# A change to a kernel

A Trainium2 kernel in raw Bass. Each change is traced through the code before it is run; then its result is given, and at the end why.

## The inputs

The reference program's inputs, by name, type and shape:

~~~text
L0_attn_x: float32 [4, 1024, 128]
L0_attn_log_A_diag: float32 [128, 16]
L0_attn_B_w: float32 [16, 128]
L0_attn_C_w: float32 [128, 16]
L0_attn_D_vec: float32 [128]
L0_ffn_ln1_w: float32 [128]
L0_ffn_ln1_b: float32 [128]
L0_ffn_ln2_w: float32 [128]
L0_ffn_ln2_b: float32 [128]
L0_ffn_conv_w: float32 [128, 1, 3]
L0_ffn_attn_w: float32 [128, 384]
L0_ffn_proj_w: float32 [128, 128]
L0_ffn_router_w: float32 [128, 4]
L0_ffn_expert_wv: float32 [4, 128, 1024]
L0_ffn_expert_proj: float32 [4, 512, 128]
~~~

## The kernel

This version passes the check below. Parts that the changes do not touch are left out, as marked.

~~~python
from contextlib import ExitStack
import numpy as np
import concourse.bass as bass
# ... lines 4 to 9 stand in the diff
P = 128
NB = 4
T = 1024
D = 128
S = 16
CH = 8
G = D * S // P
NH = 16
HD = 8
HG = 4
KT = T // P
NE = 4
# ... lines 22 to 27 stand in the diff
VC = 9
VW = 32
C_IDENT, C_MASKQ, C_MASKK = 0, P, 2 * P
C_COS, C_SIN = 3 * P, 3 * P + T
C_DS = C_SIN + T
C_DD = C_DS + S
# ... lines 34 to 40 stand in the diff
    c[:, C_IDENT:C_IDENT + P] = np.eye(P)
    c[:, C_MASKQ:C_MASKQ + P] = np.where(n[None, :] > n[:, None], MASKED, 0.0)
    c[:, C_MASKK:C_MASKK + P] = np.where(n[:, None] > n[None, :], MASKED, 0.0)
    inv = (1.0 / 10000.0 ** (np.arange(0, HD, 2, dtype=np.float32) / HD)).astype(np.float32)
# ... lines 45 to 48 left out
    c[:, C_DS:C_DS + S] = (n % S)[:, None] == np.arange(S)[None, :]
    c[:, C_DD:C_DD + 8] = (n // S)[:, None] == np.arange(8)[None, :]
    j = n // S
    r = np.arange(CH)
# ... lines 53 to 58 stand in the diff
        self.eng, self.sem, self.base, self.n = eng, sem, 0, 0
    def done(self, ins):
        ins.then_inc(self.sem, 1)
        self.n += 1
    def sync(self):
        self.eng.wait_ge(self.sem, self.base + self.n)
    def link(self, ins):
        self.done(ins)
        self.sync()
# ... lines 68 to 86 left out
def place(n, heads, i):
    at = heads.index(i)
    per = 4 if n == 128 else 2 if n == 256 else 1
    return at // per, (at % per) * n
def layer_kernel(nc, const, x, log_a, b_w, c_w, d_vec, ln1_w, ln1_b, ln2_w, ln2_b, conv_w,
                 attn_w, proj_w, router_w, expert_wv, expert_proj, out):
    ctx = ExitStack()
    with ctx:
        def sb(name, shape, dt=F32):
            return ctx.enter_context(nc.sbuf_tensor(name, shape, dt))
        def sem(name):
# ... lines 98 to 103 stand in the diff
        mask_k = sb("mask_k", [P, P], BF16)
        w_qkv = sb("w_qkv", [P, 3 * D])
        w_rot = sb("w_rot", [P, 2 * D])
        w_proj = sb("w_proj", [P, D])
        w_router = sb("w_router", [P, NE])
        vecs = sb("vecs", [P, 8])
        x1 = sb("x1", [P, NB, CH, D])
        v_all = sb("v_all", [P, NB, KT, NH, VC])
        o_all = sb("o_all", [P, NB, KT, D])
# ... lines 113 to 124 stand in the diff
                return t
        ra = Region()
        cos = ra("cos", [P, T])
        sin = ra("sin", [P, T])
# ... lines 129 to 164 left out
        rb = Region()
# ... lines 166 to 169 left out
        oT = [rb(f"oT{n}", [P, 512]) for n in range(2)]
        mx = [rb(f"mx{n}", [P, 4, KT]) for n in range(2)]
        mxb = [rb(f"mxb{n}", [P, 4, 4]) for n in range(2)]
        m_neg = rb("m_neg", [32, P])
# ... lines 174 to 190 stand in the diff
        scc = [rc(f"scc{u}", [P, 4, CH]) for u in range(2)]
# ... lines 192 to 202 stand in the diff
        s_weights = sem("weights_loaded")
        s_experts = sem("experts_loaded")
        s_set_act = sem("setup_act")
        s_set_dve = sem("setup_dve")
# ... lines 207 to 252 left out
        s_on = sem("half_normalised")
# ... lines 254 to 258 left out
        s_acc = [sem(f"acc_started{u}") for u in range(2)]
        s_varc = [sem(f"variance2_ready{u}") for u in range(2)]
        s_sdc = [sem(f"deviation2_ready{u}") for u in range(2)]
        s_zz = [sem(f"zz_ready{u}") for u in range(2)]
        s_zt = [sem(f"zz_transposed{u}") for u in range(2)]
# ... lines 264 to 287 stand in the diff
                (cst[:, :], const[:, 0:C_COS]), (small[:, :], const[:, C_DS:C_ALL]),
                (lg_d[:, :], log_a), (cw_d[:, :], c_w),
                (lg_g[:, :], log_a.rearrange("(g e) s -> g (e s)", e=8)),
                (cw_g[:, :], c_w.rearrange("(g e) s -> g (e s)", e=8)),
                (bw_s[:, :], b_w), (dv[:, :], d_vec.rearrange("(d o) -> d o", o=1)),
            ):
                sp.dma_start(dst, src).then_inc(s_params, 16)
            for u in range(2):
                sp.dma_start(xt[u][:, :, :], x_v[u]).then_inc(s_x[u], 16)
            for dst, src in (
# ... lines 298 to 303 left out
                (vecs[:, 3:4], ln2_b.rearrange("(d o) -> d o", o=1)),
                (vecs[:, 4:7], conv_w.rearrange("c o k -> c (o k)")),
            ):
                sp.dma_start(dst, src).then_inc(s_weights, 16)
# ... lines 308 to 313 stand in the diff
                        for j, s, credit in ((0, s_cast1, 0), (1, s_cast2, 0), (2, s_cast3, CAST3_CREDIT)):
                            sp.wait_ge(s[k], 2 * i + u + 1 + credit)
                            dst = dram[2 * i + u].rearrange("h j d t -> j h d t")[j]
                            sp.dma_start(dst, part[k][j][:, :]
                                         ).then_inc(s_stored[k], 16)
            for k in range(2):
                sp.wait_ge(s_stored[k], 16 * 3 * NB + STORED_CREDIT)
            sp.wait_ge(s_clear, 2)
            def stage(b, g):
                q_g = q_parts[b].rearrange("h j d t -> (j d) h t")[:, 4 * g:4 * g + 4, :]
                k_g = k_parts[b].rearrange("h j d t -> (j d) h t")[:, 4 * g:4 * g + 4, :]
                for i in range(3):
                    sp.dma_start(qs[g][24 * i:24 * i + 24, :, :], q_g).then_inc(s_stage[g], 16)
                    for j in range(3):
                        at = 24 * i + 8 * j
                        sp.dma_start(ks[g][at:at + 8, :, :], k_g[8 * i:8 * i + 8]).then_inc(s_stage[g], 16)
                sp.dma_start(qs[g][96:99, :, :], zero3[:, :].unsqueeze(1).broadcast_to([3, 4, T])
                             ).then_inc(s_stage[g], 16)
            def max_rows(n, g):
                sp.wait_ge(s_mp, n + 1)
                for j in range(3):
                    sp.dma_start(qs[g][96 + j:97 + j, :, :], m_part[j][:, :]).then_inc(s_mrow, 16)
            for g in range(HG):
# ... lines 337 to 344 stand in the diff
                    max_rows(g - 1, g - 1)
                if g >= 2:
                    sp.wait_ge(s_es, NEU * (g - 1))
                    stage(1, g - 2)
            with sp.Fori(1, NB - 1) as b:
                for g in range(HG):
                    max_rows(4 * b + g - 1, (g + 3) % 4)
                    sp.wait_ge(s_es, NEU * (4 * b + g - 1))
                    stage(b + 1 if g >= 2 else b, (g + 2) % 4)
            for g in range(HG):
                n = 4 * (NB - 1) + g
                max_rows(n - 1, (g + 3) % 4)
                if g < 2:
# ... lines 358 to 363 stand in the diff
                    sp.dma_start(out_v[2 * i + u], zz[u][:, :, :]).then_inc(s_out[u], 16)
            for u in range(2):
                sp.wait_ge(s_out[u], 32 + OUT_CREDIT)
        @block.tensor
        def _(pe):
            mm = nc.tensor.matmul
            def tp(out_, in_, k=P):
                return nc.tensor.transpose(out_, in_, ident[0:k, 0:k])
            pe.sem_inc(s_mr, MR_CREDIT)
            pe.sem_inc(s_ex, EX_CREDIT)
            for u in range(2):
# ... lines 375 to 382 stand in the diff
            tp(ps[:, 1, 0:P], a_rep[:, :, :].rearrange("d j s -> d (j s)"))
            tp(ps[:, 1, P:2 * P], c_rep[:, :, :].rearrange("d j s -> d (j s)"))
            tp(ps[:, 2, 0:G], lg_g[:, :], G)
            tp(ps[:, 2, G:2 * G], cw_g[:, :], G).then_inc(s_set_pe, 1)
# ... lines 387 to 452 left out
            def max_unit(n, b, g, idx):
# ... lines 454 to 457 left out
                pe.wait_ge(s_mr, NMU * n + idx - 1 + MR_CREDIT)
# ... lines 459 to 469 left out
            def exp_unit(n, g, idx):
# ... lines 471 to 474 left out
                pe.wait_ge(s_ex, NEU * n + idx - 1 + EX_CREDIT)
                diag = q0 == P * j
                for h in heads:
                    bank, col = place(nq, heads, h)
                    first = col == 0
# ... lines 480 to 488 left out
            def weigh(n, par, idx):
# ... lines 490 to 494 left out
                pe.wait_ge(s_ex, NEU * n + idx + 1 + EX_CREDIT)
# ... lines 496 to 500 left out
            def turn_max(n, par):
                pe.wait_ge(s_mg, n + 1)
                tp(ps[0:32, MISC, 0:P], mx[par][:, :, :].rearrange("p h t -> p (h t)")).then_inc(s_mt, 1)
# ... lines 504 to 508 left out
            def step(mn, mb, mg, en, eg, first_exp=False, last_exp=False):
# ... lines 510 to 516 left out
                for k in range(NEU):
# ... lines 518 to 521 left out
                    if k == 2 and not first_exp:
                        pe.wait_ge(s_on, 2 * en - 1)
                        turn_out(en - 1, 1)
                    if k == 5:
                        if not first_exp:
                            pe.wait_ge(s_on, 2 * en)
# ... lines 528 to 552 left out
            step(None, None, None, 4 * NB - 2, 2)
            step(None, None, None, 4 * NB - 1, 3, last_exp=True)
            pe.wait_ge(s_on, 2 * 4 * NB - 1)
            turn_out(4 * NB - 1, 1)
# ... lines 557 to 564 stand in the diff
                        last = tp(ps[:, 4 * u + t // 4, (t % 4) * P:(t % 4 + 1) * P], o_in[u][:, t, :])
                    last.then_inc(s_otr[u], 1)
                for u in range(2):
                    pe.wait_ge(s_oca[u], i + 1)
                    for r in range(CH):
                        last = mm(ps[:, 4 * u + 2 + r // 4, (r % 4) * P:(r % 4 + 1) * P],
                                  ocT[u][:, :, r], w_proj[:, :], start=(r % 4 == 0), stop=True,
                                  skip_group_check=True)
                    last.then_inc(s_pj[u], 1)
                for u in range(2):
                    pe.wait_ge(s_zz[u], i + 1)
# ... lines 576 to 578 left out
                for u in range(2):
                    pe.wait_ge(s_h2[u], i + 1)
                    for r in range(CH):
                        last = mm(ps[:, 4 * u + 2, r * NE:(r + 1) * NE], h2T[u][:, r, :], w_router[:, :],
# ... lines 583 to 615 stand in the diff
            for k in range(2):
                act.sem_inc(s_stored[k], STORED_CREDIT)
            act.sem_inc(s_pv, PV_CREDIT)
            act.sem_inc(s_ot, OT_CREDIT)
            act.wait_ge(s_params, 16 * 8)
            A(lg_d[:, :], lg_d[:, :], ACT.Exp)
            A(lg_g[:, :], lg_g[:, :], ACT.Exp).then_inc(s_set_act, 1)
            act.wait_ge(s_set_dve, 2)
            A(pu[:, :], aT[:, :], ACT.Exp, scale=small[:, C_PU - C_DS:C_PU - C_DS + 1])
            for r in range(CH):
                at = C_PI - C_DS + r
# ... lines 627 to 631 left out
            with act.Fori(0, 2) as i:
# ... lines 633 to 636 left out
                for m in range(2):
                    for u in range(2):
                        act.wait_ge(s_var[u], 2 * i + m + 1)
                        src = mv[u][:, :, 1] if m == 0 else sc[u][:, 3, :]
                        A(sc[u][:, 4 * m, :], src, ACT.Sqrt, bias=eps_t[:, 0:1]).then_inc(s_sd[u], 1)
# ... lines 642 to 649 left out
                for k in range(2):
                    for u in range(2):
# ... lines 652 to 654 left out
                        A(part[k][0][:, :], tq[k][:, :], ACT.Copy).then_inc(s_cast1[k], 1)
                        act.wait_ge(s_rest1[k], m + 1)
                        A(part[k][1][:, :], tr[k][:, :], ACT.Copy).then_inc(s_cast2[k], 1)
# ... lines 658 to 663 left out
            def negate_max(n, first=False):
# ... lines 665 to 667 left out
                A(m_neg[:, :], ps[0:32, 5, 0:P], ACT.Copy, scale=-1.0).then_inc(s_mn, 1)
            def copy_out(n, half):
# ... lines 670 to 672 left out
                A(oT[half][:, :], ps[:, 4, :], ACT.Copy).then_inc(s_oc, 1)
            def exps(n, max_n):
                for k, (half, j, q0, nq, heads) in enumerate(EXPU):
# ... lines 676 to 679 left out
                    if nq == 384:
                        src = ps[:, pair:pair + 2, 0:nq]
                        dst = pT[k % 4][:, 0:w].rearrange("p (h q) -> p h q", h=2)
                    else:
                        src = banks(pair, 2)[:, 0:w]
                        dst = pT[k % 4][:, 0:w]
                    A(dst, src, ACT.Exp, scale=SCALE).then_inc(s_ex, 1)
# ... lines 687 to 699 left out
            with act.Fori(0, 2) as i:
                for u in range(2):
                    act.wait_ge(s_otr[u], i + 1 + OTR_CREDIT)
# ... lines 703 to 721 stand in the diff
            V = nc.vector
            chain = Chain(dve, s_dve)
            for k in range(2):
                dve.sem_inc(s_cast3[k], CAST3_CREDIT)
            def merge_halves(to, stats, tmp):
                m0, m1, v0, v1 = (stats[:, :, c] for c in (1, 4, 2, 5))
                V.tensor_tensor(tmp[:, 0, :], m0, m1, ALU.add)
                V.tensor_tensor(tmp[:, 1, :], m0, m1, ALU.subtract)
                chain.link(V.tensor_tensor(tmp[:, 2, :], v0, v1, ALU.add))
                V.tensor_scalar(to[:, :, 0], tmp[:, 0, :], 0.5, None, ALU.mult)
                chain.link(V.scalar_tensor_tensor(out=tmp[:, 3, :], in0=tmp[:, 1, :], scalar=0.25,
                                                  in1=tmp[:, 1, :], op0=ALU.mult, op1=ALU.mult))
                return V.scalar_tensor_tensor(out=to[:, :, 1], in0=tmp[:, 2, :], scalar=1.0 / D,
                                              in1=tmp[:, 3, :], op0=ALU.mult, op1=ALU.add)
            V.memset(eps_t[:, :], EPS)
            V.memset(b_pad[:, :], 0.0)
# ... lines 738 to 743 stand in the diff
            V.tensor_copy(mask_k[:, :], cst[:, C_MASKK:C_MASKK + P])
            V.tensor_scalar(diag_d[:, :], ident, dv[:, 0:1], None, ALU.mult)
            V.tensor_copy(c_rep[:, :, :], cw_d[:, :].unsqueeze(1).broadcast_to([P, CH, S]))
# ... lines 747 to 750 left out
            V.tensor_tensor(diag_d[:, :], diag_d[:, :], ident, ALU.add).then_inc(s_set_dve, 1)
# ... lines 752 to 767 left out
            for r in range(CH):
                at = C_CM - C_DS + r
# ... lines 770 to 775 left out
            base = chain.n
            with dve.Fori(0, 2) as i:
# ... lines 778 to 791 left out
                for u in range(2):
# ... lines 793 to 796 left out
                    merge_halves(mv[u], st[u], hv[u]).then_inc(s_var[u], 1)
                for u in range(2):
# ... lines 799 to 808 left out
                    V.reciprocal(sc[u][:, 5, :], sc[u][:, 4, :]).then_inc(s_x1[u], 1)
                for u in range(2):
                    dve.wait_ge(s_hT[u], i + 1)
                    for k in range(3):
                        if k == 0:
                            ins = V.tensor_scalar(hc[u][:, :], hT[u][:, 0:T], vecs[:, 4:5], None, ALU.mult)
                        else:
                            ins = V.scalar_tensor_tensor(out=hc[u][:, :], in0=hT[u][:, k:T + k],
# ... lines 817 to 820 left out
                        else:
                            ins.then_inc(s_hc[u], 1)
# ... lines 823 to 831 left out
            for k in range(2):
                dve.wait_ge(s_stored[k], 16 * 3 * NB + STORED_CREDIT)
# ... lines 834 to 841 left out
            def reduce_unit(n, par, idx):
                t, k0, nk, heads, chunk = MAXU[idx]
                dve.wait_ge(s_ms, NMU * n + idx + 1)
# ... lines 845 to 847 left out
                V.tensor_reduce(dst, ps[:, 6 + idx % 2, 0:m * nk].rearrange("p (h k) -> p h k", h=m),
                                AX_X, ALU.max).then_inc(s_mr, 1)
# ... lines 850 to 853 left out
            def normalise(n, b, eg, half):
# ... lines 855 to 859 left out
                V.tensor_tensor(dst, o[:, :, :, 0:HD], rden[half][:, :, :].unsqueeze(3).broadcast_to([P, 4, 4, HD]),
                                ALU.mult).then_inc(s_on, 1)
# ... lines 862 to 880 left out
            base = chain.base + chain.n
            with dve.Fori(1, NB) as b:
# ... lines 883 to 885 left out
                         b - 1 if g < 3 else b)
                assert chain.n == B_CHAIN, chain.n
            chain.base, chain.n = base + B_CHAIN * (NB - 1), 0
# ... lines 889 to 912 stand in the diff
                                    banks(4 * u + 2, 2).rearrange("p (r d) -> p r d", d=D), ALU.add
                                    ).then_inc(s_x2[u], 1)
                for u in range(2):
# ... lines 916 to 922 stand in the diff
                    pk = pick[u]
                    chain.link(V.tensor_reduce(lmax[u][:, :], lg, AX_X, ALU.max))
                    chain.link(V.tensor_tensor(pk[:, :, :], lg, lmax[u][:, :].unsqueeze(2).broadcast_to([P, CH, NE]),
# ... lines 926 to 974 stand in the diff
            for k in range(2):
                w = w_qkv[:, k * D:(k + 1) * D].rearrange("c (h a d) -> c h a d", a=2, d=HD // 2)
                r = w_rot[:, k * D:(k + 1) * D].rearrange("c (h a d) -> c h a d", a=2, d=HD // 2)
# ... lines 978 to 983 left out
            G_.memset(decay[:, :, 0:1], 0.0).then_inc(s_set_pool, 1)
            with pool.Fori(0, 2) as i:
# ... lines 986 to 990 left out
                for k in range(2):
                    for u in range(2):
                        m = 2 * i + u
                        pool.wait_ge(s_rope[u], 2 * i + k + 1 + ROPE_CREDIT)
                        G_.tensor_tensor(tq[k][:, :], tq[k][:, :], tr[k][:, :], ALU.add).then_inc(s_sum[k], 1)
# ... lines 996 to 1003 left out
            for k in range(2):
                pool.wait_ge(s_stored[k], 16 * 3 * NB + STORED_CREDIT)
# ... lines 1006 to 1010 left out
            G_.memset(vs[1][:, :, :, :].rearrange("p t h c -> p (t h c)"), 0.0).then_inc(s_clear, 1)
# ... lines 1012 to 1016 left out
            def max_parts(n, first=False):
# ... lines 1018 to 1020 left out
                G_.tensor_tensor(m_part[0][:, :], m_neg[:, :], ones[:, :], ALU.mult).then_inc(s_mpc, 1)
                pool.wait_ge(s_mpc, 3 * n + 1)
                G_.tensor_tensor(m_res[:, :], m_neg[:, :], m_part[0][:, :], ALU.subtract).then_inc(s_mpc, 1)
                pool.wait_ge(s_mpc, 3 * n + 2)
                G_.tensor_tensor(m_part[1][:, :], m_res[:, :], ones[:, :], ALU.mult).then_inc(s_mpc, 1)
                pool.wait_ge(s_mpc, 3 * n + 3)
                G_.tensor_tensor(m_part[2][:, :], m_res[:, :], m_part[1][:, :], ALU.subtract).then_inc(s_mp, 1)
# ... lines 1028 to 1040 left out
            with pool.Fori(0, 2) as i:
                for u in range(2):
                    pool.wait_ge(s_otr[u], i + OTR_CREDIT)
                    pool.wait_ge(s_on, 2 * 4 * NB)
# ... lines 1045 to 1052 stand in the diff
_OUTS = [((NB, T, D), "float32")]
def kernel(**inputs):
    import numpy as _np
    import concourse.bacc as _bacc
# ... lines 1057 to 1064 left out
    for i, (shape, dtype) in enumerate(_OUTS):
# ... lines 1066 to 1070 left out
~~~

## The check

Each version is built for the chip and then run in the instruction-level simulator with its race detector on. The run must end, and the outputs must be finite and agree with the reference within bounds. A version can fail by a data race, a semaphore race, a deadlock, NaN or inf, wrong values, a read of memory that it has not written, or a refusal by the build. The simulator fills memory that was never written with NaN and refuses most reads of bytes that still belong to an earlier tile.

## Change 1, to the kernel above

~~~diff
--- before.py
+++ after.py
@@ -4,6 +4,7 @@
 from concourse import mybir
 F32 = mybir.dt.float32
 BF16 = mybir.dt.bfloat16
+U32 = mybir.dt.uint32
 ALU = mybir.AluOpType
 ACT = mybir.ActivationFunctionType
 AX_X = mybir.AxisListType.X
@@ -22,6 +23,10 @@
 DFF = 512
 FT = DFF // P
 EPS = 1e-5
+TILES = NB * KT + NE
+REGION = NB * T + P
+ROWS = NE * REGION + NE * P
+WE = 2 * DFF + FT * D
 MASKED = -1e30
 RATE_MAX = 1e4
 SCALE = float(1.0 / np.sqrt(np.float32(HD)))
@@ -34,7 +39,13 @@
 C_PU = C_DD + 8
 C_PI = C_PU + 1
 C_CM = C_PI + CH
-C_ALL = C_CM + CH
+C_ONE = C_CM + CH
+C_LOW = C_ONE + P
+C_K = C_LOW + P
+C_TI = C_K + NB * KT
+C_ER = C_TI + TILES
+C_P = C_ER + NE
+C_ALL = C_P + 1
 def constants():
     c = np.zeros((P, C_ALL), np.float32)
     n = np.arange(P)
@@ -53,6 +64,12 @@
     c[:, C_PU] = -(CH - 1 - j)
     c[:, C_PI:C_PI + CH] = -np.maximum(r[None, :] - j[:, None], 0)
     c[:, C_CM:C_CM + CH] = r[None, :] >= j[:, None]
+    c[:, C_ONE:C_ONE + P] = 1.0
+    c[:, C_LOW:C_LOW + P] = n[:, None] < n[None, :]
+    c[:, C_K:C_K + NB * KT] = P * np.arange(NB * KT)
+    c[:, C_TI:C_TI + TILES] = np.arange(TILES)
+    c[:, C_ER:C_ER + NE] = REGION * np.arange(NE) - 1
+    c[:, C_P] = n
     return c
 class Chain:
     def __init__(self, eng, sem):
@@ -98,6 +115,8 @@
             return ctx.enter_context(nc.semaphore(name))
         cst = sb("cst", [P, C_COS])
         small = sb("small", [P, C_ALL - C_DS])
+        def con(at, n):
+            return small[:, at - C_DS:at - C_DS + n]
         ident = cst[:, C_IDENT:C_IDENT + P]
         ident_b = sb("ident_b", [P, P], BF16)
         mask_q = sb("mask_q", [P, P], BF16)
@@ -113,12 +132,13 @@
         eps_t = sb("eps_t", [P, 1])
         ones = sb("ones", [32, P])
         zero3 = sb("zero3", [3, T], BF16)
+        zrow = sb("zrow", [P, D])
         region = nc.sbuf_base + 64 - nc.sbuf_base % 64
         class Region:
             def __init__(self):
                 self.at = region
             def __call__(self, name, shape, dt=F32):
-                size = int(np.prod(shape[1:])) * (4 if dt == F32 else 2)
+                size = int(np.prod(shape[1:])) * (2 if dt == BF16 else 4)
                 t = nc.alloc_sbuf_tensor_at(name, shape, dt, offset=self.at)
                 self.at += -(-size // 64) * 64
                 assert self.at <= nc.sbuf_usable_end, (name, self.at)
@@ -174,17 +194,13 @@
         m_res = rb("m_res", [32, P])
         m_part = [rb(f"m_part{j}", [32, P], BF16) for j in range(3)]
         rden = [rb(f"rden{n}", [P, 4, 4]) for n in range(2)]
-        w_val = rb("w_val", [P, NE, 2 * DFF])
-        w_out = rb("w_out", [P, NE, FT, D])
+        w_exp = rb("w_exp", [P, NE, WE])
         rc = Region()
         o_in = [rc(f"o_in{u}", [P, KT, D]) for u in range(2)]
         ocT = [rc(f"ocT{u}", [P, P, CH]) for u in range(2)]
         x2 = [rc(f"x2{u}", [P, CH, D]) for u in range(2)]
-        acc = [rc(f"acc{u}", [P, CH, D]) for u in range(2)]
         zz = [rc(f"zz{u}", [P, CH, D]) for u in range(2)]
         h2T = [rc(f"h2T{u}", [P, CH, P]) for u in range(2)]
-        gate = [rc(f"gate{n}", [P, 512]) for n in range(3)]
-        act_v = [rc(f"act_v{n}", [P, FT, 512]) for n in range(2)]
         stc = [rc(f"stc{u}", [P, CH, 6]) for u in range(2)]
         mvc = [rc(f"mvc{u}", [P, CH, 2]) for u in range(2)]
         hvc = [rc(f"hvc{u}", [P, 4, CH]) for u in range(2)]
@@ -192,11 +208,38 @@
         lmax = [rc(f"lmax{u}", [P, CH]) for u in range(2)]
         pick = [rc(f"pick{u}", [P, CH, NE]) for u in range(2)]
         left = [rc(f"left{u}", [P, CH]) for u in range(2)]
+        rowc = [rc(f"rowc{u}", [P, NE]) for u in range(2)]
+        incl = [rc(f"incl{u}", [P, CH, NE]) for u in range(2)]
+        offs = [rc(f"offs{u}", [P, NE]) for u in range(2)]
+        rank = [rc(f"rank{u}", [P, CH]) for u in range(2)]
+        count = rc("count", [P, NE])
+        zero8 = rc("zero8", [P, CH])
+        dest = rc("dest", [P, NB, CH], U32)
+        dest_now = [rc(f"dest_now{u}", [P, CH], U32) for u in range(2)]
+        tail = rc("tail", [P, NE], U32)
+        above = rc("above", [P, NE, NB * KT])
+        tiles_e = rc("tiles_e", [P, NE])
+        cum_e = rc("cum_e", [P, NE])
+        jump_e = rc("jump_e", [P, NE])
+        past = rc("past", [P, TILES, NE])
+        past_j = rc("past_j", [P, TILES, NE])
+        tile_f = rc("tile_f", [P, 2, TILES])
+        tile_expert = rc("tile_expert", [P, TILES], U32)
+        tile_row = rc("tile_row", [P, TILES], U32)
+        h_row = [rc(f"h_row{k}", [P, D]) for k in range(4)]
+        hT_t = [rc(f"hT_t{k}", [P, P]) for k in range(2)]
+        w_st = [rc(f"w_st{k}", [P, WE]) for k in range(2)]
+        gate = [rc(f"gate{k}", [P, FT, P]) for k in range(2)]
+        act_v = [rc(f"act_v{k}", [P, FT, P]) for k in range(2)]
+        y_row = [rc(f"y_row{k}", [P, D]) for k in range(4)]
+        assert rc.at <= rb.at - 4 * NE * WE
         ps = ctx.enter_context(nc.psum_tensor("ps", [P, 8, 512], F32))
         def banks(a, n):
             return ps[:, a:a + n, :].rearrange("p a c -> p (a c)")
         q_parts = nc.dram_tensor("q_parts", (NB, NH, 3, HD, T), BF16, kind="Internal").ap()
         k_parts = nc.dram_tensor("k_parts", (NB, NH, 3, HD, T), BF16, kind="Internal").ap()
+        h_sorted = nc.dram_tensor("h_sorted", (ROWS, D), F32, kind="Internal").ap()
+        y_sorted = nc.dram_tensor("y_sorted", (ROWS, D), F32, kind="Internal").ap()
         x_v = x.rearrange("b (p r) d -> b p r d", r=CH)
         out_v = out.rearrange("b (p r) d -> b p r d", r=CH)
         s_params = sem("params_loaded")
@@ -264,24 +307,42 @@
         s_h2 = [sem(f"h2T_ready{u}") for u in range(2)]
         s_lg = [sem(f"logits_ready{u}") for u in range(2)]
         s_pk = [sem(f"experts_picked{u}") for u in range(2)]
+        s_rc = [sem(f"rows_counted{u}") for u in range(2)]
+        s_rp = [sem(f"ranks_ready{u}") for u in range(2)]
+        s_dest = [sem(f"rows_chosen{u}") for u in range(2)]
+        s_scat = [sem(f"tokens_scattered{u}") for u in range(2)]
+        s_zfree = [sem(f"zz_free{u}") for u in range(2)]
+        s_plan = sem("tiles_planned")
+        s_tail = sem("tails_cleared")
+        s_zrow = sem("zeros_ready")
+        s_zero = sem("spare_rows_cleared")
+        s_hrow = [sem(f"tokens_loaded{k}") for k in range(4)]
+        s_tT = sem("tokens_transposed")
+        s_hTt = sem("tokens_turned")
+        s_wst = sem("expert_weights_copied")
         s_gv = sem("gate_value_ready")
         s_sg = sem("gate_silu_ready")
         s_av = sem("activations_ready")
         s_yy = sem("expert_out_ready")
-        s_ya = sem("expert_out_added")
+        s_yr = sem("expert_out_copied")
+        s_yst = [sem(f"expert_out_stored{k}") for k in range(4)]
+        s_yg = [sem(f"expert_out_gathered{u}") for u in range(2)]
+        s_fin = [sem(f"sum_ready{u}") for u in range(2)]
         s_res = [sem(f"result_ready{u}") for u in range(2)]
         s_out = [sem(f"result_stored{u}") for u in range(2)]
         block = ctx.enter_context(nc.Block())
         VC_CREDIT = ROPE_CREDIT = CAST3_CREDIT = 1
         STORED_CREDIT = 16
         MR_CREDIT, EX_CREDIT, PV_CREDIT, OC_CREDIT, OT_CREDIT = 2, 2, 4, 1, 2
-        OTR_CREDIT, OUT_CREDIT, AV_CREDIT, YA_CREDIT = 1, 16, 1, 1
+        OTR_CREDIT, OUT_CREDIT, ZFREE_CREDIT, PK_CREDIT = 1, 16, 1, 1
         NMU, NEU = len(MAXU), len(EXPU)
         STAGE = 16 * 13
         MROW = 16 * 3
         HALF0 = sum(1 for e in EXPU if e[0] == 0)
-        UNITS = 2 * NE * 2 * FT
-        CHUNKS = 2 * NE * 2
+        def tile_turn(k, slot):
+            if isinstance(k, int):
+                return 16 * (k // 4 + 1)
+            return 4 * (k - slot) + 16
         @block.sync
         def _(sp):
             for dst, src in (
@@ -308,6 +369,11 @@
             for u in range(2):
                 sp.wait_ge(s_xtr[u], 1)
                 sp.dma_start(xt[u][:, :, :], x_v[2 + u]).then_inc(s_x[u], 16)
+            sp.wait_ge(s_zrow, 1)
+            sp.dma_start(h_sorted[NE * REGION:ROWS, :].rearrange("(k p) d -> p k d", p=P),
+                         zrow[:, :].unsqueeze(1).broadcast_to([P, NE, D])).then_inc(s_zero, 16)
+            sp.dma_start(y_sorted.rearrange("(k p) d -> p k d", p=P),
+                         zrow[:, :].unsqueeze(1).broadcast_to([P, ROWS // P, D])).then_inc(s_zero, 16)
             with sp.Fori(0, 2) as i:
                 for k, dram in ((0, q_parts), (1, k_parts)):
                     for u in range(2):
@@ -337,8 +403,9 @@
                 stage(0, g)
                 if g == 1:
                     for e in range(NE):
-                        sp.dma_start(w_val[:, e, :], expert_wv[e]).then_inc(s_experts, 16)
-                        sp.dma_start(w_out[:, e, :, :], expert_proj[e].rearrange("(f p) d -> p f d", p=P)
+                        sp.dma_start(w_exp[:, e, 0:2 * DFF], expert_wv[e]).then_inc(s_experts, 16)
+                        sp.dma_start(w_exp[:, e, 2 * DFF:WE].rearrange("p (f d) -> p f d", d=D),
+                                     expert_proj[e].rearrange("(f p) d -> p f d", p=P)
                                      ).then_inc(s_experts, 16)
             for g in range(HG):
                 if g >= 1:
@@ -358,6 +425,28 @@
                     sp.wait_ge(s_es, NEU * (n - 1))
                     stage(NB - 1, g + 2)
             max_rows(4 * NB - 1, 3)
+            sp.wait_ge(s_zero, 16 * 2)
+            sp.wait_ge(s_plan, 1)
+            for u in range(2):
+                sp.wait_ge(s_scat[u], 16 * 2 * CH)
+            sp.wait_ge(s_tail, 16 * NE)
+            def load_tile(k, slot, wait=True):
+                if wait:
+                    sp.wait_ge(s_tT, k - 3)
+                row = sp.value_load(tile_row[0:1, bass.ds(k, 1)], min_val=0, max_val=ROWS - P)
+                sp.dma_start(h_row[slot][:, :], h_sorted[bass.ds(row, P), :]).then_inc(s_hrow[slot], 16)
+            def store_tile(k, slot):
+                sp.wait_ge(s_yr, k + 1)
+                row = sp.value_load(tile_row[0:1, bass.ds(k, 1)], min_val=0, max_val=ROWS - P)
+                sp.dma_start(y_sorted[bass.ds(row, P), :], y_row[slot][:, :]).then_inc(s_yst[slot], 16)
+            for k in range(4):
+                load_tile(k, k, wait=False)
+            with sp.Fori(0, TILES // 4 - 1) as m:
+                for j in range(4):
+                    load_tile(4 * m + 4 + j, j)
+                    store_tile(4 * m + j, j)
+            for j in range(4):
+                store_tile(TILES - 4 + j, j)
             with sp.Fori(0, 2) as i:
                 for u in range(2):
                     sp.wait_ge(s_res[u], i + 1)
@@ -375,8 +464,8 @@
                 pe.sem_inc(s_vc[u], VC_CREDIT)
                 pe.sem_inc(s_rope[u], ROPE_CREDIT)
             pe.sem_inc(s_oc, OC_CREDIT)
-            pe.sem_inc(s_av, AV_CREDIT)
-            pe.sem_inc(s_ya, YA_CREDIT)
+            for u in range(2):
+                pe.sem_inc(s_rp[u], PK_CREDIT)
             pe.wait_ge(s_params, 16 * 8)
             tp(ps[:, 0, 0:S], bw_s[:, :], S).then_inc(s_set_pe, 1)
             pe.wait_ge(s_set_dve, 1)
@@ -557,8 +646,6 @@
             pe.wait_ge(s_on, 2 * 4 * NB)
             pe.wait_ge(s_experts, 16 * 2 * NE)
             with pe.Fori(0, 2) as i:
-                pe.wait_ge(s_av, UNITS * i + AV_CREDIT)
-                pe.wait_ge(s_ya, CHUNKS * i + YA_CREDIT)
                 for u in range(2):
                     pe.wait_ge(s_oin[u], i + 1)
                     for t in range(KT):
@@ -583,33 +670,52 @@
                                   start=(r == 0), stop=True, skip_group_check=True)
                     last.then_inc(s_lg[u], 1)
                 for u in range(2):
-                    pe.wait_ge(s_pk[u], i + 1)
-                def down(c):
-                    e = c // 2 % NE
-                    pe.wait_ge(s_av, UNITS * i + FT * (c + 1) + AV_CREDIT)
-                    if c >= 2:
-                        pe.wait_ge(s_ya, CHUNKS * i + c - 1 + YA_CREDIT)
-                    for r in range(4):
-                        for f in range(FT):
-                            last = mm(ps[:, 6 + c % 2, r * P:(r + 1) * P], act_v[c % 2][:, f, r * P:(r + 1) * P],
-                                      w_out[:, e, f, :], start=(r == 0 and f == 0), stop=(f == FT - 1),
-                                      skip_group_check=True)
-                    last.then_inc(s_yy, 1)
-                for c in range(CHUNKS):
-                    u, e, ch = c // (2 * NE), c // 2 % NE, c % 2
+                    pe.wait_ge(s_rc[u], i + 1)
+                    mm(ps[:, 4 * u + 3, 0:NE], con(C_LOW, P), rowc[u][:, :], start=True, stop=True,
+                       skip_group_check=True)
+                    mm(ps[:, 4 * u + 3, NE:2 * NE], con(C_ONE, P), rowc[u][:, :], start=False, stop=True,
+                       skip_group_check=True).then_inc(s_rp[u], 1)
+            for u in range(2):
+                pe.wait_ge(s_dest[u], 2)
+            def turn_tile(k, s4, s2):
+                pe.wait_ge(s_hrow[s4], tile_turn(k, s4))
+                tp(ps[:, 4 + s2, 0:P], h_row[s4][:, :]).then_inc(s_tT, 1)
+            def up(k, s2, first=False):
+                pe.wait_ge(s_hTt, k + 1)
+                pe.wait_ge(s_wst, k + 1)
+                if not first:
+                    pe.wait_ge(s_av, k - 1)
+                for v in range(2):
                     for f in range(FT):
-                        idx = FT * c + f
-                        if idx >= 3:
-                            pe.wait_ge(s_av, UNITS * i + idx - 2 + AV_CREDIT)
-                        for v in range(2):
-                            col = v * DFF + f * P
-                            last = mm(ps[:, 2 * (idx % 3) + v, :], w_val[:, e, col:col + P],
-                                      h2T[u][:, 4 * ch:4 * ch + 4, :].rearrange("p r t -> p (r t)"),
-                                      start=True, stop=True)
-                        last.then_inc(s_gv, 1)
-                    if c:
-                        down(c - 1)
-                down(CHUNKS - 1)
+                        last = mm(ps[:, 2 * s2 + v, f * P:(f + 1) * P], w_st[s2][:, v * DFF + f * P:v * DFF + (f + 1) * P],
+                                  hT_t[s2][:, :], start=(f == 0), stop=True, skip_group_check=True)
+                    last.then_inc(s_gv, 1)
+            def down(k, s2, first=False):
+                pe.wait_ge(s_av, k + 1)
+                if not first:
+                    pe.wait_ge(s_yr, k - 1)
+                for f in range(FT):
+                    last = mm(ps[:, 6 + s2, 0:D], act_v[s2][:, f, :], w_st[s2][:, 2 * DFF + f * D:2 * DFF + (f + 1) * D],
+                              start=(f == 0), stop=(f == FT - 1))
+                last.then_inc(s_yy, 1)
+            turn_tile(0, 0, 0)
+            up(0, 0, first=True)
+            turn_tile(1, 1, 1)
+            def work(k, j, start=2):
+                up(k, j % 2, first=(start < 2))
+                turn_tile(k + 1, (j + 1) % 4, (j + 1) % 2)
+                down(k - 1, (j + 1) % 2, first=(start < 3))
+            work(1, 1, 1)
+            work(2, 2, 2)
+            work(3, 3, 3)
+            with pe.Fori(1, TILES // 4 - 1) as m:
+                for j in range(4):
+                    work(4 * m + j, j, 4)
+            for j in range(3):
+                work(TILES - 4 + j, j, 4)
+            up(TILES - 1, 1)
+            down(TILES - 2, 0)
+            down(TILES - 1, 1)
         @block.scalar
         def _(act):
             A = nc.scalar.activation
@@ -703,19 +809,41 @@
                     A(ocT[u][:, :, :].rearrange("c p r -> c (p r)"), banks(4 * u, 2), ACT.Copy
                       ).then_inc(s_oca[u], 1)
                 for u in range(2):
-                    act.wait_ge(s_varc[u], 2 * i + 1)
+                    act.wait_ge(s_varc[u], i + 1)
                     A(scc[u][:, 0, :], mvc[u][:, :, 1], ACT.Sqrt, bias=eps_t[:, 0:1]).then_inc(s_sdc[u], 1)
                 for u in range(2):
                     act.wait_ge(s_zt[u], i + 1)
                     A(h2T[u][:, :, :].rearrange("c r p -> c (r p)"), banks(4 * u, 2), ACT.Identity,
                       scale=vecs[:, 2:3], bias=vecs[:, 3:4]).then_inc(s_h2[u], 1)
-                for idx in range(UNITS):
-                    act.wait_ge(s_gv, UNITS * i + idx + 1)
-                    if idx >= 3:
-                        act.wait_ge(s_av, UNITS * i + idx - 2 + AV_CREDIT)
-                    A(gate[idx % 3][:, :], ps[:, 2 * (idx % 3), :], ACT.Silu).then_inc(s_sg, 1)
-                for u in range(2):
-                    act.wait_ge(s_varc[u], 2 * i + 2)
+            def turned(k, s2, first=False):
+                act.wait_ge(s_tT, k + 1)
+                if not first:
+                    act.wait_ge(s_gv, 2 * (k - 1))
+                A(hT_t[s2][:, :], ps[:, 4 + s2, 0:P], ACT.Identity, scale=vecs[:, 2:3], bias=vecs[:, 3:4]
+                  ).then_inc(s_hTt, 1)
+            def silu(k, s2, first=False):
+                act.wait_ge(s_gv, 2 * k + 1)
+                if not first:
+                    act.wait_ge(s_av, k - 1)
+                A(gate[s2][:, :, :], ps[:, 2 * s2, :].rearrange("p (f t) -> p f t", t=P), ACT.Silu
+                  ).then_inc(s_sg, 1)
+            turned(0, 0, first=True)
+            silu(0, 0, first=True)
+            turned(1, 1, first=True)
+            for k in range(1, 4):
+                silu(k, k % 2, first=(k < 2))
+                turned(k + 1, (k + 1) % 2)
+            with act.Fori(1, TILES // 4 - 1) as m:
+                for j in range(4):
+                    silu(4 * m + j, j % 2)
+                    turned(4 * m + j + 1, (j + 1) % 2)
+            for k in range(TILES - 4, TILES):
+                silu(k, k % 2)
+                if k < TILES - 1:
+                    turned(k + 1, (k + 1) % 2)
+            with act.Fori(0, 2) as i:
+                for u in range(2):
+                    act.wait_ge(s_varc[u], 2 + i + 1)
                     A(scc[u][:, 0, :], mvc[u][:, :, 1], ACT.Sqrt, bias=eps_t[:, 0:1]).then_inc(s_sdc[u], 1)
         @block.vector
         def _(dve):
@@ -738,6 +866,7 @@
             for u in range(2):
                 V.memset(hT[u][:, 0:2], 0.0)
             V.memset(zero3[:, :], 0.0)
+            V.memset(zrow[:, :], 0.0).then_inc(s_zrow, 1)
             dve.wait_ge(s_params, 16 * 8)
             V.tensor_copy(ident_b[:, :], ident)
             V.tensor_copy(mask_q[:, :], cst[:, C_MASKQ:C_MASKQ + P])
@@ -889,24 +1018,26 @@
             step(None, None, 4 * NB - 2, NB - 1, 2, NB - 1)
             step(None, None, 4 * NB - 1, NB - 1, 3, NB - 1)
             normalise(4 * NB - 1, NB - 1, 3, 1)
-            C_CHAIN = 30
+            def moments(u, src):
+                for r in range(CH):
+                    last = V.bn_stats(stc[u][:, r, :], src[:, r, :])
+                chain.link(last)
+                merge_halves(mvc[u], stc[u], hvc[u]).then_inc(s_varc[u], 1)
+            def normal(u, src, count_, free, signal):
+                dve.wait_ge(s_sdc[u], count_)
+                dve.wait_ge(s_varc[u], count_)
+                chain.link(V.reciprocal(scc[u][:, 1, :], scc[u][:, 0, :]))
+                free()
+                for r in range(CH):
+                    last = V.tensor_scalar(zz[u][:, r, :], src[:, r, :], mvc[u][:, r, 0:1],
+                                           scc[u][:, 1, r:r + 1], ALU.subtract, ALU.mult)
+                last.then_inc(signal, 1)
+            V.memset(zero8[:, :], 0.0)
+            chain.link(V.memset(count[:, :], 0.0))
+            C_CHAIN = 36
             base = chain.base + chain.n
             with dve.Fori(0, 2) as i:
                 chain.base, chain.n = base + C_CHAIN * i, 0
-                def moments(u, src):
-                    for r in range(CH):
-                        last = V.bn_stats(stc[u][:, r, :], src[:, r, :])
-                    chain.link(last)
-                    merge_halves(mvc[u], stc[u], hvc[u]).then_inc(s_varc[u], 1)
-                def normal(u, src, count, free, signal):
-                    dve.wait_ge(s_sdc[u], count)
-                    dve.wait_ge(s_varc[u], count)
-                    chain.link(V.reciprocal(scc[u][:, 1, :], scc[u][:, 0, :]))
-                    free()
-                    for r in range(CH):
-                        last = V.tensor_scalar(zz[u][:, r, :], src[:, r, :], mvc[u][:, r, 0:1],
-                                               scc[u][:, 1, r:r + 1], ALU.subtract, ALU.mult)
-                    last.then_inc(signal, 1)
                 for u in range(2):
                     dve.wait_ge(s_pj[u], i + 1)
                     V.tensor_tensor(x2[u][:, :, :], x1[:, 2 * i + u, :, :],
@@ -916,7 +1047,7 @@
                     dve.wait_ge(s_x2[u], i + 1)
                     moments(u, x2[u])
                 for u in range(2):
-                    normal(u, x2[u], 2 * i + 1, lambda: dve.wait_ge(s_out[u], 16 * i + OUT_CREDIT), s_zz[u])
+                    normal(u, x2[u], i + 1, lambda: dve.wait_ge(s_zfree[u], i + ZFREE_CREDIT), s_zz[u])
                 for u in range(2):
                     dve.wait_ge(s_lg[u], i + 1)
                     lg = ps[:, 4 * u + 2, 0:CH * NE].rearrange("p (r e) -> p r e", e=NE)
@@ -926,49 +1057,93 @@
                                                ALU.is_ge))
                     chain.link(V.tensor_scalar(left[u][:, :], pk[:, :, 0], -1.0, 1.0, ALU.mult, ALU.add))
                     for e in range(1, NE):
-                        ins = V.tensor_tensor(pk[:, :, e], pk[:, :, e], left[u][:, :], ALU.mult)
-                        if e == NE - 1:
-                            ins.then_inc(s_pk[u], 1)
-                        else:
-                            chain.link(ins)
+                        chain.link(V.tensor_tensor(pk[:, :, e], pk[:, :, e], left[u][:, :], ALU.mult))
+                        if e < NE - 1:
                             chain.link(V.tensor_tensor(left[u][:, :], left[u][:, :], pk[:, :, e], ALU.subtract))
-                def add(c):
-                    u, e, ch = c // (2 * NE), c // 2 % NE, c % 2
-                    dve.wait_ge(s_yy, CHUNKS * i + c + 1)
-                    dve.wait_ge(s_ya, CHUNKS * i + c + YA_CREDIT)
-                    if c == 0:
-                        for w in range(2):
-                            dve.wait_ge(s_acc[w], i + 1)
-                            dve.wait_ge(s_pk[w], i + 1)
-                    for r in range(4):
-                        last = V.scalar_tensor_tensor(
-                            out=acc[u][:, 4 * ch + r, :], in0=ps[:, 6 + c % 2, r * P:(r + 1) * P],
-                            scalar=pick[u][:, 4 * ch + r, e:e + 1], in1=acc[u][:, 4 * ch + r, :],
-                            op0=ALU.mult, op1=ALU.add)
-                    last.then_inc(s_ya, 1)
-                for c in range(CHUNKS):
-                    for f in range(FT):
-                        idx = FT * c + f
-                        dve.wait_ge(s_sg, UNITS * i + idx + 1)
-                        if f == 0 and c >= 2:
-                            dve.wait_ge(s_yy, CHUNKS * i + c - 1)
-                        V.tensor_tensor(act_v[c % 2][:, f, :], ps[:, 2 * (idx % 3) + 1, :], gate[idx % 3][:, :],
-                                        ALU.mult).then_inc(s_av, 1)
-                        if f == 2 and c:
-                            add(c - 1)
-                add(CHUNKS - 1)
-                dve.wait_ge(s_ya, CHUNKS * (i + 1) + YA_CREDIT)
-                for u in range(2):
-                    moments(u, acc[u])
-                for u in range(2):
-                    normal(u, acc[u], 2 * i + 2, lambda: None, s_res[u])
+                    V.tensor_reduce(rowc[u][:, :], pk[:, :, :].rearrange("p r e -> p e r"), AX_X, ALU.add
+                                    ).then_inc(s_rc[u], 1)
+                    for e in range(NE):
+                        last = V.tensor_tensor_scan(incl[u][:, :, e], pk[:, :, e], zero8[:, :], 0.0, ALU.add, ALU.add)
+                    chain.link(last)
+                for u in range(2):
+                    dve.wait_ge(s_rp[u], i + 1 + PK_CREDIT)
+                    chain.link(V.tensor_tensor(offs[u][:, :], ps[:, 4 * u + 3, 0:NE], count[:, :], ALU.add))
+                    V.tensor_tensor(count[:, :], ps[:, 4 * u + 3, NE:2 * NE], count[:, :], ALU.add)
+                    chain.link(V.tensor_tensor(offs[u][:, :], offs[u][:, :], con(C_ER, NE), ALU.add))
+                    chain.link(V.tensor_tensor(incl[u][:, :, :], incl[u][:, :, :],
+                                               offs[u][:, :].unsqueeze(1).broadcast_to([P, CH, NE]), ALU.add))
+                    chain.link(V.tensor_tensor(incl[u][:, :, :], incl[u][:, :, :], pick[u][:, :, :], ALU.mult))
+                    chain.link(V.tensor_reduce(rank[u][:, :], incl[u][:, :, :], AX_X, ALU.add))
+                    V.tensor_copy(dest[:, 2 * i + u, :], rank[u][:, :])
+                    V.tensor_copy(dest_now[u][:, :], rank[u][:, :]).then_inc(s_dest[u], 1)
                 assert chain.n == C_CHAIN, chain.n
+            chain.base, chain.n = base + 2 * C_CHAIN, 0
+            V.tensor_tensor(above[:, :, :], count[:, :].unsqueeze(2).broadcast_to([P, NE, NB * KT]),
+                            con(C_K, NB * KT).unsqueeze(1).broadcast_to([P, NE, NB * KT]), ALU.is_gt)
+            chain.link(V.tensor_scalar(offs[0][:, :], count[:, :], con(C_P, 1), None, ALU.add))
+            V.tensor_reduce(tiles_e[:, :], above[:, :, :], AX_X, ALU.add)
+            chain.link(V.tensor_tensor(offs[1][:, :], offs[0][:, :], con(C_ER, NE), ALU.add))
+            chain.link(V.tensor_scalar(tail[:, :], offs[1][:, :], 1.0, None, ALU.add))
+            chain.link(V.tensor_copy(cum_e[:, :], tiles_e[:, :]))
+            for e in range(1, NE):
+                chain.link(V.tensor_tensor(cum_e[:, e:e + 1], cum_e[:, e:e + 1], cum_e[:, e - 1:e], ALU.add))
+            V.tensor_scalar(jump_e[:, :], tiles_e[:, :], -float(P), float(REGION), ALU.mult, ALU.add)
+            chain.link(V.tensor_tensor(past[:, :, :], con(C_TI, TILES).unsqueeze(2).broadcast_to([P, TILES, NE]),
+                                       cum_e[:, :].unsqueeze(1).broadcast_to([P, TILES, NE]), ALU.is_ge))
+            chain.link(V.tensor_tensor(past_j[:, :, :], past[:, :, :],
+                                       jump_e[:, :].unsqueeze(1).broadcast_to([P, TILES, NE]), ALU.mult))
+            V.tensor_reduce(tile_f[:, 0, :], past[:, :, :], AX_X, ALU.add)
+            chain.link(V.tensor_reduce(tile_f[:, 1, :], past_j[:, :, :], AX_X, ALU.add))
+            V.tensor_scalar(tile_expert[:, :], tile_f[:, 0, :], float(NE - 1), None, ALU.min)
+            V.scalar_tensor_tensor(out=tile_row[:, :], in0=con(C_TI, TILES), scalar=float(P), in1=tile_f[:, 1, :],
+                                   op0=ALU.mult, op1=ALU.add).then_inc(s_plan, 1)
+            def weigh_values(k, s2):
+                dve.wait_ge(s_gv, 2 * k + 2)
+                dve.wait_ge(s_sg, k + 1)
+                V.tensor_tensor(act_v[s2][:, :, :], ps[:, 2 * s2 + 1, :].rearrange("p (f t) -> p f t", t=P),
+                                gate[s2][:, :, :], ALU.mult).then_inc(s_av, 1)
+            def copy_y(k, s4, first=False):
+                dve.wait_ge(s_yy, k + 1)
+                if not first:
+                    dve.wait_ge(s_yst[s4], tile_turn(k, s4) - 16)
+                V.tensor_copy(y_row[s4][:, :], ps[:, 6 + s4 % 2, 0:D]).then_inc(s_yr, 1)
+            weigh_values(0, 0)
+            for k in range(1, 4):
+                weigh_values(k, k % 2)
+                copy_y(k - 1, k - 1, first=True)
+            weigh_values(4, 0)
+            copy_y(3, 3, first=True)
+            for k in range(5, 8):
+                weigh_values(k, k % 2)
+                copy_y(k - 1, (k - 1) % 4)
+            with dve.Fori(2, TILES // 4) as m:
+                for j in range(4):
+                    weigh_values(4 * m + j, j % 2)
+                    copy_y(4 * m + j - 1, (j + 3) % 4)
+            copy_y(TILES - 1, 3)
+            for u in range(2):
+                dve.wait_ge(s_acc[u], 2)
+            F_CHAIN = 8
+            base = chain.base + chain.n
+            with dve.Fori(0, 2) as i:
+                chain.base, chain.n = base + F_CHAIN * i, 0
+                for u in range(2):
+                    dve.wait_ge(s_yg[u], 16 * CH * (i + 1))
+                    V.tensor_tensor(x2[u][:, :, :], x2[u][:, :, :], x1[:, 2 * i + u, :, :], ALU.add
+                                    ).then_inc(s_fin[u], 1)
+                for u in range(2):
+                    dve.wait_ge(s_fin[u], i + 1)
+                    moments(u, x2[u])
+                for u in range(2):
+                    normal(u, x2[u], 2 + i + 1, lambda: dve.wait_ge(s_out[u], 16 * i + OUT_CREDIT), s_res[u])
+                assert chain.n == F_CHAIN, chain.n
         @block.gpsimd
         def _(pool):
             G_ = nc.gpsimd
             for u in range(2):
                 pool.sem_inc(s_otr[u], OTR_CREDIT)
                 pool.sem_inc(s_out[u], OUT_CREDIT)
+                pool.sem_inc(s_zfree[u], ZFREE_CREDIT)
             G_.memset(ones[:, :], 1.0).then_inc(s_pool, 1)
             G_.memset(v_all[:, :, :, :, :].rearrange("p b t h c -> p (b t h c)"), 1.0).then_inc(s_pool, 1)
             pool.wait_ge(s_weights, 16 * 10)
@@ -1045,8 +1220,46 @@
                     G_.tensor_copy(o_in[u][:, :, :], o_all[:, 2 * i + u, :, :]).then_inc(s_oin[u], 1)
                 for u in range(2):
                     pool.wait_ge(s_x2[u], i + 1)
-                    G_.tensor_tensor(acc[u][:, :, :], x1[:, 2 * i + u, :, :], x2[u][:, :, :], ALU.add
+                    pool.wait_ge(s_on, 2 * 4 * NB)
+                    G_.tensor_tensor(x1[:, 2 * i + u, :, :], x1[:, 2 * i + u, :, :], x2[u][:, :, :], ALU.add
                                      ).then_inc(s_acc[u], 1)
+                for u in range(2):
+                    pool.wait_ge(s_on, 2 * 4 * NB)
+                    pool.wait_ge(s_dest[u], i + 1)
+                    for r in range(CH):
+                        G_.indirect_dma_start(
+                            out=h_sorted, out_offset=bass.IndirectOffsetOnAxis(ap=dest_now[u][:, r:r + 1], axis=0),
+                            in_=zz[u][:, r, :], in_offset=None).then_inc(s_scat[u], 16)
+                for u in range(2):
+                    pool.wait_ge(s_scat[u], 16 * CH * (i + 1))
+                    pool.sem_inc(s_zfree[u], 1)
+            pool.wait_ge(s_plan, 1)
+            for e in range(NE):
+                G_.indirect_dma_start(out=h_sorted, out_offset=bass.IndirectOffsetOnAxis(ap=tail[:, e:e + 1], axis=0),
+                                      in_=zrow[:, :], in_offset=None).then_inc(s_tail, 16)
+            def copy_weights(k, s2, first=False):
+                if not first:
+                    pool.wait_ge(s_yy, k - 1)
+                e = pool.value_load(tile_expert[0:1, bass.ds(k, 1)], min_val=0, max_val=NE - 1)
+                G_.tensor_copy(w_st[s2][:, :], w_exp[:, e, :]).then_inc(s_wst, 1)
+            for k in range(4):
+                copy_weights(k, k % 2, first=(k < 2))
+            with pool.Fori(1, TILES // 4) as m:
+                for j in range(4):
+                    copy_weights(4 * m + j, j % 2)
+            for k in range(4):
+                pool.wait_ge(s_yst[k], tile_turn(TILES - 4 + k, k))
+            for u in range(2):
+                pool.wait_ge(s_acc[u], 2)
+            for i in range(2):
+                for u in range(2):
+                    if i > 0:
+                        pool.wait_ge(s_res[u], i)
+                    for r in range(CH):
+                        G_.indirect_dma_start(
+                            out=x2[u][:, r, :], out_offset=None, in_=y_sorted,
+                            in_offset=bass.IndirectOffsetOnAxis(ap=dest[:, 2 * i + u, r:r + 1], axis=0)
+                        ).then_inc(s_yg[u], 16)
 _INS = ["L0_attn_x", "L0_attn_log_A_diag", "L0_attn_B_w", "L0_attn_C_w", "L0_attn_D_vec", "L0_ffn_ln1_w",
         "L0_ffn_ln1_b", "L0_ffn_ln2_w", "L0_ffn_ln2_b", "L0_ffn_conv_w", "L0_ffn_attn_w", "L0_ffn_proj_w",
         "L0_ffn_router_w", "L0_ffn_expert_wv", "L0_ffn_expert_proj"]
~~~

### Trace

**Step 1. The hunks, in order.**
- Imports and constants: U32 is added. TILES = 36, REGION = 4224, ROWS = 17408, WE = 1536, and `small` gains 329 columns.
- Memory: `con()` and `zrow` are added, and the Region size rule now covers U32. `w_val`/`w_out` become `w_exp`. `acc` is dropped; rank, plan and tile buffers and two DRAM tensors are added.
- Semaphores: the `s_ya` and `s_av` credits go, and `s_rc, s_rp, s_dest, s_scat, s_zfree, s_plan, s_tail, s_zrow, s_zero, s_hrow, s_tT, s_hTt, s_wst, s_yr, s_yst, s_yg, s_fin` arrive.
- SP: zero fills, `load_tile`, `store_tile`.
- PE: rank matmuls in bank 4u+3, then `turn_tile` (banks 4, 5), `up` (0 to 3), `down` (6, 7).
- ACT: `turned`, `silu`, and a second loop for the square roots.
- DVE: ranks, plan, tile products, final norm.
- Pool: x1 updated in place, scatters, tails, weight copies, gathers.

**Step 2. Space.** `w_exp` takes 4·4·1536 = 24576 B, the same as the old 16384 + 8192. The new `rc` total: five pairs of 4096 B are 40960; old small tiles 1536; rank tiles 640; count to tail 448; plan tiles 2560; tile buffers 2048+1024+12288+4096+4096+2048 = 25600. The sum is 71744 B, guarded by `assert rc.at <= rb.at - 4 * NE * WE`. The `rb` lines 166 to 169 are left out, so that comparison cannot be completed. The staging tiles hold 4·T bf16 per partition, eight tiles of 8192 B, so 65536 B stand there already. `oT` adds 4096 B, and `mx`, `vs` and `pT` add more, which probably exceeds the need. Persistent growth is under 2 KiB.

**Step 3. Chain counts.** In the first loop, per u, `moments` gives 3 links and `normal` 1. Picking gives 3 + 5 + 1 scan = 9, and ranking gives 5. That is 18·2 = 36 = C_CHAIN. The last loop gives 4·2 = 8 = F_CHAIN. Both asserts hold.

**Step 4. Ranks.** Is the destination right? `con(C_LOW, P)` holds k < m, so the matmul gives the tokens of earlier partitions. The scan is inclusive along r, and C_ER subtracts 1 and adds 4224·e. After the multiply by `pick`, the reduce keeps one term. `count` takes the ones-matmul total after `offs` has read it. The second matmul uses start=False on columns 4 to 7; the Trainium skill's PSUM page says start clears the whole bank's bits, so these columns overwrite. The values stay below 2^24, and both `zero8` and `count` are set once the linked memset has been waited for.

**Step 5. Bank 4u+3 across trips.** PE lost its top-of-loop waits. In trip 1 the projection writes bank 4u+3, which DVE read in trip 0 for `offs` and `count`. PE first waits `s_oin[u] >= 2`. Pool reaches that copy only after waiting `s_dest[u] >= 1` for both u in trip 0. That increment follows both reads on DVE, so the order stands.

**Step 6. zz, dest_now, x1, x2.** Trip 1 of DVE waits `i + ZFREE_CREDIT` = 2 on `s_zfree`, raised after `s_scat[u] >= 128`. That frees `zz`, and `dest_now` is written later still. Pool changes x1 after `s_x2`, once DVE has read it. DVE's last loop waits `s_acc[u] >= 2`. PE's read of `zz` precedes `s_dest` through the logits.

**Step 7. The plan.** `above` counts ceil(count/128). Tile row = 128t plus the jumps (4224 − 128·tiles_e) of finished experts. With total = 32 and t = 35 it gives 4480 + 16896 − 4096 = 17280 = ROWS − P, the stated maximum. The total cannot be below 32 with 4096 tokens, nor above 35. `tail` = count + p + 4224e is at most 4223 within a region. `tile_expert` precedes the instruction with `s_plan` on the same in-order engine. Linked steps separate the producers from their readers: `jump_e` by `past`, `tiles_e` by the `offs[1]` link.

**Step 8. Are all h_sorted rows written?** The loaded rows are tokens, at most 127 rows past count, and spare rows. SP waits `s_zero` 32, `s_plan`, `s_scat` 256 each and `s_tail` 64. Pool issues the tails after `s_scat` reaches its totals. The spare zero fill and the token scatters touch disjoint rows: scatters stay under 16896 and the fill begins there. The scatters of one batch also name distinct rows. How coarsely the detector takes an indirect target cannot be seen from the code.

**Step 9. SP and PE tile loop.** `load_tile(4)` waits `s_tT >= 1`, so tile 0 has been transposed. PE waits `tile_turn`: k=4, slot 0 gives 32 as an integer; with m=1, j=3, tile 8 gives 4·8+16 = 48, the third load. The last tile, 35, gives 144, nine loads. `work` covers 1 to 3, then 4 to 31, then 32 to 34, followed by `up(35)`, `down(34)`, `down(35)`. The parities agree.

**Step 10. Slots and banks.** `up(k)` needs `s_av >= k-1`: DVE, which itself waited for silu, is done with banks of k−2. `turn_tile(k+1)` follows `up(k)`, whose `s_hTt >= k+1` covers ACT's read of k−1. `down(k)` waits `s_yr >= k-1`. `hT_t` is rewritten after `s_gv >= 2(k-1)`, i.e. `up(k-2)`. `gate` waits `s_av >= k-1`. `act_v` for k is written after `s_gv >= 2k+2`, and PE issues `down(k-2)` before `up(k)`; matmuls complete in order by the Trainium skill's TensorE page. `w_st` waits `s_yy >= k-1`. ACT reads bank 2·s2 while PE fills 2·s2+1, so no bank is shared.

**Step 11. y_row.** `copy_y(4)` waits 16. In the loop, m=2, j=0 copies tile 7 in slot 3 and waits 4·(7−3)+16−16 = 16: store 3 is done. Tile 35 waits 128, eight stores. The count is exact.

**Step 12. Deadlock?** `down(k-1)` needs weigh(k−1), already fed by `up(k-1)`. SP's store of tile 0 needs tiles 0 to 2, loaded up front. `turned(k+1)` needs the transpose that PE issues after `up(k)`, without a wait on ACT between. Pool's `copy_weights(k)` needs `down(k-2)`, issued in `work(k-1)`. No cycle appears.

**Step 13. w_exp on Pool.** Pool has no wait on `s_experts`. PE waits `16 * 2 * NE` before its loop, and Pool waits `s_otr[u]` at 2 in trip 1, raised by PE afterwards. The order is transitive.

**Step 14. Gathers and the end.** Pool waits 144 on each `s_yst`, covering every store, and SP issued those after `s_zero`. The second gather into `x2[u]` waits `s_res[u] >= 1`, after DVE's last read. `s_yg` is awaited at 128 and 256. `zz` waits 16 then 32 on `s_out`; its scatters ended before SP loaded tiles. ACT awaits `s_varc` at 3 and 4, following 1 and 2.

**Step 15. Operands.** Pool touches no PSUM, PSUM writes are fp32, no DVE instruction takes two PSUM inputs, and the index copies are fp32 to uint32 in SBUF.

**Step 16. Weighing.** No fault was found. The riskiest new access is PE's trip-1 write of bank 4u+3 after its top waits left; Pool's `pool.wait_ge(s_dest[u], i + 1)` before the next `s_oin` closes it. What remains open is the unseen space total and the treatment of unordered indirect writes. The forecast is a pass.

Verdict before the run: it passes the check (chance of passing: 77 in 100).

### Result

The version passed the check.

## Why change 1 passed

A near version failed with a data race:

~~~text
PsumBankConflict: PSUM bank conflict (core 0): Activation READ(ps) and the earlier PE WRITE(ps) both use PSUM bank 0, partitions 0-31, and nothing orders them: the earlier instruction is PE instruction #3693 and engine Activation is only synchronized with PE instructions through #3690.
Prior Instruction I-4135 :  PE Matmult out=[dt.float32@ps_set+384:[[4096, 128], [1, 128]]] in=[dt.float32@hT_t0_185_set:[[128, 128], [1, 128]], dt.float32@w_st0_187_set+384:[[1536, 128], [1, 128]]] start_tensor_calc=False stop_tensor_calc=True tile_size=(128, 128) tile_position=(0, 0) 
[cut]
~~~

From that version to this one (the hunks that bear on the fault; 8 others are left out):

~~~diff
--- before.py
+++ after.py
@@ -683,13 +685,12 @@
                 pe.wait_ge(s_wst, k + 1)
                 if not first:
-                    pe.wait_ge(s_av, 2 * (k - 1))
-                for f in range(FT):
-                    for v in range(2):
+                    pe.wait_ge(s_av, k - 1)
+                for v in range(2):
+                    for f in range(FT):
                         last = mm(ps[:, 2 * s2 + v, f * P:(f + 1) * P], w_st[s2][:, v * DFF + f * P:v * DFF + (f + 1) * P],
                                   hT_t[s2][:, :], start=(f == 0), stop=True, skip_group_check=True)
-                    if f % 2:
-                        last.then_inc(s_gv, 1)
+                    last.then_inc(s_gv, 1)
             def down(k, s2, first=False):
-                pe.wait_ge(s_av, 2 * (k + 1))
+                pe.wait_ge(s_av, k + 1)
                 if not first:
                     pe.wait_ge(s_yr, k - 1)
@@ -822,10 +823,9 @@
                   ).then_inc(s_hTt, 1)
             def silu(k, s2, first=False):
-                for h in range(2):
-                    act.wait_ge(s_gv, 2 * k + h + 1)
-                    if h == 0 and not first:
-                        act.wait_ge(s_av, 2 * (k - 1))
-                    A(gate[s2][:, 2 * h:2 * h + 2, :], ps[:, 2 * s2, 256 * h:256 * h + 256].rearrange(
-                        "p (f t) -> p f t", t=P), ACT.Silu).then_inc(s_sg, 1)
+                act.wait_ge(s_gv, 2 * k + 1)
+                if not first:
+                    act.wait_ge(s_av, k - 1)
+                A(gate[s2][:, :, :], ps[:, 2 * s2, :].rearrange("p (f t) -> p f t", t=P), ACT.Silu
+                  ).then_inc(s_sg, 1)
             turned(0, 0, first=True)
             silu(0, 0, first=True)
@@ -1099,9 +1099,8 @@
                                    op0=ALU.mult, op1=ALU.add).then_inc(s_plan, 1)
             def weigh_values(k, s2):
-                for h in range(2):
-                    dve.wait_ge(s_sg, 2 * k + h + 1)
-                    V.tensor_tensor(act_v[s2][:, 2 * h:2 * h + 2, :],
-                                    ps[:, 2 * s2 + 1, 256 * h:256 * h + 256].rearrange("p (f t) -> p f t", t=P),
-                                    gate[s2][:, 2 * h:2 * h + 2, :], ALU.mult).then_inc(s_av, 1)
+                dve.wait_ge(s_gv, 2 * k + 2)
+                dve.wait_ge(s_sg, k + 1)
+                V.tensor_tensor(act_v[s2][:, :, :], ps[:, 2 * s2 + 1, :].rearrange("p (f t) -> p f t", t=P),
+                                gate[s2][:, :, :], ALU.mult).then_inc(s_av, 1)
             def copy_y(k, s4, first=False):
                 dve.wait_ge(s_yy, k + 1)
~~~

The place most easily broken is the split of the gate and value products over two PSUM banks per tile. Here `up` runs `for v in range(2)` outside `for f in range(FT)` and increments `s_gv` once per v. All four matmuls into bank 2·s2 therefore finish before `act.wait_ge(s_gv, 2 * k + 1)` passes. While ACT reads that bank, PE fills 2·s2+1, which DVE reads only after `dve.wait_ge(s_gv, 2 * k + 2)`. Reuse by tile k+2 waits `s_av >= k+1`, and that product already waited for `s_sg`.

The near version looped f outside v and incremented after f=1. ACT then read columns 0 to 255 of bank 0 while PE still wrote f=2 and f=3 there. The message fits: the write is `ps_set+384`, so f=3, v=0. ACT was synchronised through #3690 (f=1, v=1), and #3693 is three matmuls later. Disjoint columns do not help. The message names the bank and partitions as the conflict, and the Trainium skill's PSUM page says two engines must not be in one bank and quadrant at once. The page reports wrong read data on trn2. Neither version was run on a chip.

The trace in hindsight. The forecast was right. Step 10 decided it: "ACT reads bank 2·s2 while PE fills 2·s2+1". It did not spell out that the increment follows four matmuls of one v, the exact line the near version lacks. Step 16 named bank 4u+3 as riskiest, while the near version broke in banks 0 to 3. Step 2's "probably exceeds the need" rests on left-out `rb` lines. The pass settles that the space assert holds, and that the simulator accepts the unordered scatters of step 8. The latter is not settled for a chip, though the rows are disjoint by the printed arithmetic.

To carry over. When a matmul group is handed over in parts, check that each semaphore increment falls where PE has finished with the whole PSUM bank the reader opens, not merely with the reader's columns.
